# A change to a kernel

A Trainium2 kernel in Tile. Each change is traced through the code before it is run; then its result is given, and at the end why.

## The inputs

From the reference program:

~~~python
kernel_name = 'mk_gps_d4_gnn_r8_b511d7'
~~~

The reference program's inputs, by name, type and shape:

~~~text
x: float32 [512, 768]
src: int32 [8704]
dst: int32 [8704]
edge_attr_256: float32 [8704, 256]
edge_type_3: int32 [8704]
edge_type_4: int32 [8704]
L0_gnn_Wn: float32 [768, 768]
L0_gnn_bn: float32 [768]
L0_gnn_We: float32 [768, 256]
L0_gnn_be: float32 [768]
L0_gnn_W1: float32 [3, 768, 1536]
L0_gnn_b1: float32 [3, 768]
L0_gnn_ln_g: float32 [3, 768]
L0_gnn_ln_b: float32 [3, 768]
L0_gnn_W2: float32 [3, 768, 768]
L0_gnn_b2: float32 [3, 768]
L0_gnn_Wqkv: float32 [2304, 768]
L0_gnn_bqkv: float32 [2304]
L0_gnn_Wo: float32 [768, 768]
L0_gnn_bo: float32 [768]
L0_mix_qkv_w: float32 [2304, 768]
L0_mix_qkv_b: float32 [2304]
L0_mix_proj_w: float32 [768, 768]
L0_mix_proj_b: float32 [768]
L0_mix_rf: float32 [256, 96]
L0_ffn_Ws: float32 [768, 8]
L0_ffn_bs: float32 [8]
L0_ffn_W1: float32 [8, 768, 384]
L0_ffn_b1: float32 [8, 384]
L0_ffn_W2: float32 [8, 384, 768]
L0_ffn_b2: float32 [8, 768]
L1_gnn_W1: float32 [3, 768, 768]
L1_gnn_q1: float32 [768, 4]
L1_gnn_k1: float32 [768, 4]
L1_gnn_b1: float32 [768]
L1_gnn_W2: float32 [3, 768, 768]
L1_gnn_q2: float32 [768, 1]
L1_gnn_k2: float32 [768, 1]
L1_gnn_b2: float32 [768]
L1_mix_W_qkv: float32 [768, 2304]
L1_mix_W_proj: float32 [768, 768]
L1_mix_b_proj: float32 [768]
L1_mix_gamma: float32 [768]
L1_mix_beta: float32 [768]
L1_mix_random_features: float32 [256, 64]
L1_ffn_in_weight: float32 [384, 768]
L1_ffn_in_bias: float32 [384]
L1_ffn_out_weight: float32 [384, 768]
L2_gnn_W1: float32 [4, 768, 768]
L2_gnn_root1: float32 [768, 768]
L2_gnn_b1: float32 [768]
L2_gnn_W2: float32 [4, 768, 768]
L2_gnn_root2: float32 [768, 768]
L2_gnn_b2: float32 [768]
L2_gnn_W3: float32 [4, 768, 768]
L2_gnn_root3: float32 [768, 768]
L2_gnn_b3: float32 [768]
L2_mix_w_qkv: float32 [768, 2304]
L2_mix_w_proj: float32 [768, 768]
L2_mix_b_proj: float32 [768]
L2_ffn_Wg: float32 [768, 8]
L2_ffn_W1: float32 [8, 768, 384]
L2_ffn_b1: float32 [8, 384]
L2_ffn_W2: float32 [8, 384, 768]
L2_ffn_b2: float32 [8, 768]
L3_gnn_W_fc: float32 [64, 64]
L3_gnn_attn_l: float32 [12, 64]
L3_gnn_attn_r: float32 [12, 64]
L3_gnn_W_res: float32 [64, 64]
L3_mix_w_qkv: float32 [768, 2304]
L3_mix_w_proj: float32 [768, 768]
L3_mix_b_proj: float32 [768]
L3_ffn_gate_weight: float32 [16, 768]
L3_ffn_Wg: float32 [16, 3072, 768]
L3_ffn_Wu: float32 [16, 3072, 768]
L3_ffn_Wd: float32 [16, 768, 3072]
L3_ffn_Ws_g: float32 [1536, 768]
L3_ffn_Ws_u: float32 [1536, 768]
L3_ffn_Ws_d: float32 [768, 1536]
~~~

## The kernel

This version passes the check below. Parts that the changes do not touch are left out, as marked.

~~~python
from contextlib import ExitStack, nullcontext
import numpy as np
import concourse.bass as bass
import concourse.tile as tile
from concourse import mybir
from concourse._compat import with_exitstack
from concourse.masks import make_identity
F32 = mybir.dt.float32
BF16 = mybir.dt.bfloat16
F32R = mybir.dt.float32r
I16 = mybir.dt.int16
I32 = mybir.dt.int32
# ... lines 13 to 18 left out
P = 128
N = 512
NT = N // P
D = 768
KC = D // P
HW = 384
# ... lines 25 to 37 left out
HB = P // 2
# ... lines 39 to 66 left out
def _layout(i):
# ... lines 68 to 84 left out
    a["g0_bo"] = np.ascontiguousarray(i["L0_gnn_bo"][None])
# ... lines 86 to 92 left out
    a["m0_wqkv"] = _qkv(i["L0_mix_qkv_w"].T)
    a["m0_wp"] = _blocks(i["L0_mix_proj_w"].T)
    a["m0_bv"] = np.ascontiguousarray(i["L0_mix_qkv_b"][None, 2 * D :])
    a["m0_bp"] = np.ascontiguousarray(i["L0_mix_proj_b"][None])
# ... lines 97 to 112 left out
    a["m1_wp"] = _blocks(i["L1_mix_W_proj"])
    a["m1_bp"] = np.ascontiguousarray(i["L1_mix_b_proj"][None])
# ... lines 115 to 124 left out
    for m, n in (("m2", "L2_mix"), ("m3", "L3_mix")):
        a[m + "_wqkv"] = _blocks(i[n + "_w_qkv"])
        a[m + "_wp"] = _blocks(i[n + "_w_proj"])
        a[m + "_bp"] = np.ascontiguousarray(i[n + "_b_proj"][None])
# ... lines 129 to 142 left out
    at, off = {}, 0
    for n, m in cols.items():
        at[n] = (off, m.shape[1])
# ... lines 146 to 148 left out
class Net:
    def __init__(self, ctx, tc, dram, at, out):
        self.tc, self.nc, self.d, self.at, self.out = tc, tc.nc, dram, at, out
# ... lines 152 to 159 left out
        self.rowp = self.cr.enter_context(tc.tile_pool(name="rowp", bufs=2, side="right"))
# ... lines 161 to 169 left out
        nc.gpsimd.iota(self.io, pattern=[[1, N]], base=0, channel_multiplier=0)
        nc.gpsimd.dma_start(self.x, dram["x"].rearrange("(t p) d -> p t d", p=P))
        nc.gpsimd.dma_start(self.cols, dram["cols"])
# ... lines 173 to 181 stand in the diff
        self.ones = keep.tile([P, P], F32, name="ones")
        nc.gpsimd.memset(self.ones, 1.0)
        self.eps = keep.tile([P, 1], F32, name="eps")
# ... lines 185 to 211 left out
    def col(self, name, k=0, n=1, parts=P):
        o, w = self.at[name]
        assert k + n <= w
        return self.cols[:parts, o + k : o + k + n]
    def copy(self, out, in_):
        self.turn ^= 1
        if self.turn:
            self.nc.vector.tensor_copy(out, in_)
        else:
            self.nc.scalar.copy(out, in_)
    def w(self, ap, pool=None):
        parts, n = ap.shape
        t = (pool or self.wp).tile([P, WB], F32, tag="w", name="w")
        with self.tc.issue_after(self.fed) if self.early else nullcontext():
            i = self.nc.sync.dma_start(t[:parts, :n], ap)
        self.early = max(self.early - 1, 0)
        if self.gate is not None:
# ... lines 229 to 233 left out
        return t
    def wk(self, ap, pool=None):
        return self.w(ap, pool).rearrange("p (k n) -> p k n", k=KC)
# ... lines 237 to 253 stand in the diff
        sub(rest, row, out[:n])
        copies[1](mid, rest)
        sub(out[64 : 64 + n], rest, mid)
        copies[2](out[32 : 32 + n], mid)
    @property
    def copies(self):
        return [self.nc.scalar.copy] * 3
    def spread(self, j):
        return self.sel[:, j : j + 1].to_broadcast([96, P])
    def bcast(self, pool, ap, name):
        t = pool.tile([P, D], F32, name=name)
        self.nc.gpsimd.dma_start(t, bass.AP(tensor=ap.tensor, offset=ap.offset, ap=[[0, P], [1, D]]))
        return t
    def fm(self, blocks, xT, done, nbs=None):
        for nb in range(blocks.shape[0]) if nbs is None else nbs:
            ws = [self.wk(blocks[nb, kb]) for kb in range(blocks.shape[1])]
            for f in range(3):
                p = self.ps()
                self.acc(p, [(ws[k // KC][:, k % KC, f * P : (f + 1) * P], xT[k]) for k in range(len(xT))])
                done(nb * 3 + f, p)
    def fm3(self, blocks, ops, done, nbs, pool, bias=None):
        for nb in nbs:
            w = self.wk(blocks[nb, 0])
            for f in range(3):
# ... lines 278 to 281 left out
                rest = pool.tile([P, N], F32, name="rest") if pool else self.rest()
                if bias is None:
                    self.nc.scalar.activation(rest, q, AF.Copy, scale=-1.0 / TIMES)
# ... lines 285 to 300 stand in the diff
            i = self.nc.tensor.matmul(out, a, b, start=n == 0, stop=n == len(pairs) - 1)
        return i
    def narrow(self, w, xs):
        p = self.ps()
        for k in range(KC):
            g = 32 * (k % 4)
            self.nc.tensor.matmul(p[g : g + 32], w[:, k, :], xs[k], start=k < 4, stop=k + 4 >= KC)
# ... lines 308 to 327 left out
    def to_fm_last(self, x, out):
# ... lines 329 to 335 left out
        with self.tc.issue_after(self.scaled):
            for f in (2, 5):
                nc.vector.tensor_copy(out[:, f, :cut], ps[f][:, :cut])
        for f in range(0, KC, 3):
# ... lines 340 to 345 left out
            else:
                with self.tc.issue_after(i.ins):
                    i = nc.scalar.copy(*at)
        return i.ins
    def to_tm(self, xT, done):
        for t in range(NT):
            for nb in range(2):
                p = self.ps()
                for f in range(3):
                    self.tr(p[:, f * P : (f + 1) * P], xT[:, nb * 3 + f, t * P : (t + 1) * P])
                done(t, nb, p[:, :HW])
    def chunks(self, xT):
        return [xT[:, k, :] for k in range(xT.shape[1])]
# ... lines 359 to 372 left out
    def add_x(self, t, nb, p):
        xs = self.x[:, t, nb * HW : (nb + 1) * HW]
        self.nc.vector.tensor_add(xs, xs, p)
    def add_x_stats(self, t, nb, p):
        at = slice(nb * HW, (nb + 1) * HW)
        self.add_x(t, nb, p)
# ... lines 379 to 396 left out
    def edges(self, one, raw, worths):
# ... lines 398 to 403 left out
        for n, terms in enumerate(worths):
            for m, (e, u, v) in enumerate(terms):
                to = add if m else worth[:, n, :]
# ... lines 407 to 410 left out
    def counts(self, AT, EFT, deg, tmp, ones, meanwhile, then):
# ... lines 412 to 416 left out
        with ExitStack() as c:
            one = c.enter_context(tc.tile_pool(name="c_one", bufs=1))
            ep = c.enter_context(tc.tile_pool(name="c_e", bufs=8))
            sp = c.enter_context(tc.tile_pool(name="c_s", bufs=6))
# ... lines 421 to 442 left out
            def digits(k):
# ... lines 444 to 447 left out
                R = dg.tile([P, 3, N], BF16, name="R", bufs=1)
# ... lines 449 to 467 left out
            for j in range(EJ):
# ... lines 469 to 473 left out
                for b in _tiles(j, HB):
# ... lines 475 to 477 left out
                    to = sp.tile([P, 2, HB], BF16, name="to")
# ... lines 479 to 531 left out
    def counts_any(self, AT, EFT):
        nc, tc = self.nc, self.tc
        with ExitStack() as c:
            one = c.enter_context(tc.tile_pool(name="a_one", bufs=1))
            sp = c.enter_context(tc.tile_pool(name="a_s", bufs=1))
# ... lines 537 to 544 left out
            def finish(h, t, n, a1, b1, a0, b0):
# ... lines 546 to 554 left out
                R = res.tile([P, 3, N], I16, name="R")
# ... lines 556 to 560 left out
                nc.vector.scalar_tensor_tensor(b1, b1, 2 * OFF, b0, OP.add, OP.add)
                nc.scalar.copy(R[:, 1, :], b1)
                nc.vector.tensor_sub(a1, A, a1)
                nc.vector.tensor_sub(R[:, 2, :], a1, b1)
# ... lines 565 to 628 left out
    def mix0(self, xnT, checked, held, bv):
        nc, tc, d = self.nc, self.tc, self.d
        scale = 96 ** -0.5
        xs = self.chunks(xnT)
        with ExitStack() as outer, ExitStack() as c:
            attn = outer.enter_context(tc.tile_pool(name="m0_attn", bufs=1)).tile([P, NT, D], F32, name="attn")
            one = c.enter_context(tc.tile_pool(name="m0_one", bufs=1))
            two = c.enter_context(tc.tile_pool(name="m0_two", bufs=2))
# ... lines 637 to 639 left out
            half = one.tile([96, 32], F32, name="half")
            nc.gpsimd.memset(half, -0.5)
            v = one.tile([P, NT, 8, 97], F32, name="v")
# ... lines 643 to 650 stand in the diff
                qk = one.tile([97, 2, 4, N], F32, name="qk")
                for s, b in ((0, "m0_bq"), (1, "m0_bk")):
                    self.heads(d["m0_wqkv"][2 * s + g, 0], xs, qk[:96, s], b, g, scale)
                    sq = []
                    for h in range(4):
                        sq.append(two.tile([96, N], F32, name="sq", bufs=4))
                        nc.scalar.activation(sq[h], qk[:96, s, h, :], AF.Square)
# ... lines 658 to 660 left out
                    for h in range(4):
                        self.copy(qk[96:97, s, h, :], p[32 * h : 32 * h + 1])
                    if g + s == 0:
                        checked()
                for h in range(4):
                    hh = g * 4 + h
                    fk = two.tile([P, NT, 256], F32, name="fk")
                    for u in range(2):
                        p = self.ps()
                        for t in range(2):
                            at = slice((2 * u + t) * P, (2 * u + t + 1) * P)
                            self.acc(p[:, t * 256 : (t + 1) * 256], [(qk[:, 1, h, at], rf)])
                        nc.scalar.activation(fk[:, 2 * u : 2 * u + 2, :], p.rearrange("p (t m) -> p t m", t=2), AF.Exp)
                    fq = two.tile([P, 2, N], F32, name="fq")
                    for m in range(2):
                        p = self.ps()
                        self.acc(p, [(rf[:, m * P : (m + 1) * P], qk[:, 0, h, :])])
# ... lines 678 to 693 left out
                    with ExitStack() as e:
                        for i in loads if hh == 6 else ():
                            e.enter_context(tc.issue_after(i.ins))
# ... lines 697 to 702 left out
            aT = outer.enter_context(tc.tile_pool(name="m0_aT", bufs=1)).tile([P, KC, N], F32, name="aT")
            self.to_fm(attn, aT)
            with tc.issue_after(self.after):
                self.rest_of_mix = self.in_units(aT, xnT)
                next(self.rest_of_mix)
            self.operands(ops, lambda k: (xnT[:, k, :], self.rest(), None))
            for k in range(KC):
# ... lines 710 to 723 stand in the diff
    def heads(self, block, xs, out, b, g, scale):
        w = self.wk(block)
        for i in range(3):
            p = self.ps()
            self.acc(p, [(w[:, k, i * P : (i + 1) * P], xs[k]) for k in range(KC)])
            bias = self.col(b, 3 * g + i)
            for to, at in ((out[:, i, :], slice(0, 96)), (out[32 * i : 32 * i + 32, 3, :], slice(96, P))):
                self.nc.vector.tensor_scalar(to, p[at], bias[at], scale, OP.add, OP.mult)
    def project(self, c, attn, m, done=None, aT=None):
# ... lines 733 to 739 stand in the diff
            one = c.enter_context(tc.tile_pool(name="g0_one", bufs=1))
            parts = one.tile([P, NT, 2, D], F32R, tag="parts", name="parts")
            EFP = self.features(one, EFT, deg)
            def split(t, nb, v):
                at = slice(nb * HW, (nb + 1) * HW)
                nc.scalar.copy(parts[:, t, 0, at], v)
                nc.vector.tensor_sub(parts[:, t, 1, at], v, parts[:, t, 0, at].bitcast(F32))
# ... lines 747 to 754 left out
            for l in range(3):
                slices = self.sliced([d["g0_w1"][l][nb, kb] for kb in range(2) for nb in range(2)])
                ready = [next(slices) for _ in range(2)]
                def product(n, done=None):
                    first = [(0, k) for k in range(KC - 1)] + [(1, k) for k in range(KC - 2)]
                    last = [(0, KC - 1), (1, KC - 2), (1, KC - 1)]
                    for os in ((0, 1), (2,), (3,), (4,), (5,)):
                        ws, tops = [], [self.ps() for _ in os]
                        for _ in os:
                            ready.append(next(slices, None))
                            ws.append(ready.pop(0))
                        def top(pairs):
                            for w, p in zip(ws, tops):
                                for i, k in pairs:
                                    nc.tensor.matmul(p, w[:, i, k], ops[:, i, k, :], start=i + k == 0, stop=i + k == KC)
                        def rest():
                            for o, w in zip(os, ws):
# ... lines 772 to 787 left out
                        if done:
                            done(os[-1])
                product(0)
                def gathered(f):
                    p = self.ps()
                    at = slice(f * P, (f + 1) * P)
                    self.acc(p, [(parts[:, t, i, at], AT[:, t, :]) for t in range(NT) for i in range(2)])
# ... lines 795 to 797 left out
                both = one.tile([P, 2, KC, N], F32, tag="parts", name="both")
                h, hT = both[:, 0].rearrange("p k n -> p (k n)").rearrange("p (t d) -> p t d", t=NT), both[:, 1]
                seconds = []
                def turned(nb):
                    for t in range(NT):
# ... lines 803 to 809 left out
                        else:
                            seconds.append(p[:, :HW])
                    return i.ins
                def done(o):
                    if o == 4:
                        turned(0)
                product(1, done)
# ... lines 817 to 821 left out
                for _ in range(2):
                    with tc.issue_after(last):
                        last = next(self.rest_of_mix)
                for f in range(KC):
                    p = self.ps()
                    for t in range(NT):
                        with tc.issue_after(last):
# ... lines 829 to 831 left out
                self.fm(d["g0_w2"][l], self.chunks(hT),
                        lambda f, p: nc.vector.scalar_tensor_tensor(
                            nodesT[:, f, :], p, self.col("g0_b2", l * KC + f), nodesT[:, f, :], OP.add, OP.add))
                if l < 2:
                    parts = one.tile([P, NT, 2, D], F32R, tag="parts", name="parts")
                    self.operands(ops, lambda k: (nodesT[:, k, :], self.rest(), None))
                    self.to_tm_halves(nodesT, split)
                else:
                    self.to_tm(nodesT, self.add_x)
    def gnn0_any(self, nodesT, xnT, ops, EFT):
        nc, tc, d = self.nc, self.tc, self.d
        with ExitStack() as c:
# ... lines 844 to 859 left out
            self.fm(d["g0_wn"], self.chunks(xnT),
                    lambda f, p: nc.vector.tensor_scalar(nodesT[:, f, :], p, self.col("g0_bn", f), None, OP.add))
            self.to_tm(nodesT, put_nodes)
# ... lines 863 to 876 stand in the diff
                        for t in range(NT):
                            self.tr(p[:, t * P : (t + 1) * P], h[:, t, f * P : (f + 1) * P])
                        nc.scalar.activation(hT[:, f, :], p, AF.Relu, bias=self.col("g0_lb", l * KC + f),
                                             scale=self.col("g0_lg", l * KC + f))
                    self.fm(d["g0_w2"][l], self.chunks(hT),
# ... lines 882 to 885 left out
    def attention0(self, nodesT, bv):
        nc, tc, d = self.nc, self.tc, self.d
        ns = self.chunks(nodesT)
        with ExitStack() as c:
            att = c.enter_context(tc.tile_pool(name="g0_att", bufs=1))
            two = c.enter_context(tc.tile_pool(name="g0_two", bufs=2))
            with tc.issue_after(self.after):
                self.padded(self.wq1, 1, 4)
# ... lines 894 to 901 stand in the diff
                    self.heads(d["g0_wqkv"][2 * s + g, 0], ns, qk[:, s], b, g, scale)
                for h in range(4):
# ... lines 904 to 906 left out
                    for t in range(NT):
                        p = self.ps()
                        self.acc(p, [(qk[:, 0, h, t * P : (t + 1) * P], qk[:, 1, h, :])])
# ... lines 910 to 924 left out
                    if h < 3:
                        self.copy(aT[:96, 3 * g + h, :], p[:96])
# ... lines 927 to 933 stand in the diff
        with ExitStack() as c:
            one = c.enter_context(tc.tile_pool(name=f + "_one", bufs=1))
            two = c.enter_context(tc.tile_pool(name=f + "_two", bufs=2))
# ... lines 937 to 945 left out
            xs = self.chunks(xnT)
            p = self.narrow(wg, xs)
            loT = one.tile([P, N], F32, name="loT")
            if bs is None:
# ... lines 950 to 956 left out
            if fill:
                with tc.issue_after(last):
# ... lines 959 to 972 left out
            with tc.issue_after(last):
                self.acc(p[:, :32], [(self.lower, gf)])
                last = self.acc(p[:, 32:64], [(self.onesb, gf)]).ins
            if fill:
                with tc.issue_after(last):
# ... lines 978 to 989 left out
            which = one.tile([P, NB, 1], F32, name="which")
# ... lines 991 to 993 left out
            nc.vector.tensor_reduce(which, over, AX.X, OP.add)
            rows = one.tile([P, NB], I32, name="rows")
            nc.vector.tensor_scalar(rows, which[:, :, 0], float(P), self.me, OP.mult, OP.add)
            beg = one.tile([P, E], F32, name="beg")
            nc.vector.tensor_sub(beg, end, bl)
            at = one.tile([P, NT, E], F32, name="at")
# ... lines 1000 to 1011 left out
            slot = one.tile([P, NT], I32, name="slot")
            nc.vector.tensor_mul(slot, behind[:, :, 0], left[:, :, 0])
# ... lines 1014 to 1021 left out
            with tc.issue_after(last):
# ... lines 1023 to 1027 left out
            if fill:
                with tc.issue_after(last):
# ... lines 1030 to 1035 left out
            with tc.issue_after(placed):
                nc.vector.tensor_tensor(own, self.io8[:, None, :].to_broadcast([P, NB, E]),
                                        which.to_broadcast([P, NB, E]), OP.is_equal)
            b1 = one.tile([P, NB, 3, E], F32, name="b1")
            nc.vector.tensor_mul(b1, own[:, :, None, :].to_broadcast([P, NB, 3, E]),
                                 self.col(f + "_b1", 0, 3 * E).rearrange("p (e k) -> p k e", e=E)[:, None, :, :]
                                 .to_broadcast([P, NB, 3, E]))
            bias = one.tile([P, NB, 3, 1], F32, name="bias")
            nc.vector.tensor_reduce(bias, b1, AX.X, OP.add)
# ... lines 1045 to 1051 left out
            gT = one.tile([8, N], F32, name="gT")
# ... lines 1053 to 1055 left out
            nc.vector.tensor_copy(gT, p[:8])
# ... lines 1057 to 1064 left out
            diag = one.tile([P, 2, P], F32, name="diag")
            for t in range(2):
                nc.vector.tensor_scalar(diag[:, t, :], self.ident, left[:, 2 + t, :], None, OP.mult)
# ... lines 1068 to 1074 stand in the diff
                return t, nc.gpsimd.indirect_dma_start(
                    out=t, out_offset=None, in_=table.rearrange("e p n -> (e p) n"),
                    in_offset=bass.IndirectOffsetOnAxis(ap=rows[:, i : i + 1], axis=0))
            def gather(i):
                xb = two.tile([P, D], F32, name="xb", bufs=3)
                return xb, nc.gpsimd.indirect_dma_start(
                    out=xb, out_offset=None, in_=there, in_offset=bass.IndirectOffsetOnAxis(ap=who[:, i : i + 1], axis=0))
            W1, W2 = d[f + "_w1"], d[f + "_w2"]
            sent = None
            def send(fn, *args):
                nonlocal sent
                with tc.issue_after(sent) if sent else nullcontext():
# ... lines 1087 to 1132 left out
            for i in range(NA - 1):
# ... lines 1134 to 1138 left out
                after = send(pick, W2, i + 1)
# ... lines 1140 to 1145 left out
                w2 = after
# ... lines 1147 to 1153 left out
            for t in range(NT):
                ys.append(two.tile([P, D], F32, name="yb", bufs=NT))
                i = nc.gpsimd.indirect_dma_start(out=ys[t], out_offset=None, in_=back,
                                                 in_offset=bass.IndirectOffsetOnAxis(ap=slot[:, t : t + 1], axis=0))
# ... lines 1158 to 1218 left out
    def edge_softmax(self, c, qk, qk3, R, H, name):
        nc = self.nc
        one = c.enter_context(self.tc.tile_pool(name=name + "_es1", bufs=1))
        two = c.enter_context(self.tc.tile_pool(name=name + "_es2", bufs=2))
# ... lines 1223 to 1225 left out
        mid = one.tile([2 * R * H, N], BF16, name="mid")
# ... lines 1227 to 1256 left out
    def edge_rows(self, one, two, q, k, k2, top, rows, mid, R, H):
# ... lines 1258 to 1281 left out
        self.parts(rows, p[:n], rest[:n], mid, self.copies, nc.vector.tensor_sub)
    def mix1(self, aT, xnT):
        nc, tc, d = self.nc, self.tc, self.d
        xs = self.chunks(xnT)
        with ExitStack() as c:
            one = c.enter_context(tc.tile_pool(name="m1_one", bufs=1))
            two = c.enter_context(tc.tile_pool(name="m1_two", bufs=2))
# ... lines 1289 to 1295 left out
            def put_v(t, nb, p):
                h = (nb - 4) * 6
                self.copy(v[:, t, h : h + 6, :64], p.rearrange("p (h d) -> p h d", h=6))
            self.tm(d["m1_wqkv"], xs, put_v, nbs=(4, 5))
            for g in range(2):
                ext = one.tile([P, 2, 6, N], F32, name="ext")
                for s in range(2):
# ... lines 1303 to 1308 left out
                    self.fm(d["m1_wqkv"], xs, put, nbs=(2 * s + g,))
# ... lines 1310 to 1339 left out
            self.to_fm(attn, aT)
    def mix1_end(self, c, y, aT):
        nc, d = self.nc, self.d
        one = c.enter_context(self.tc.tile_pool(name="m1_end", bufs=1, side="right"))
        ga = self.bcast(one, d["m1_ga"], "ga")
        be = self.bcast(one, d["m1_be"], "be")
        for t in range(NT):
            nc.gpsimd.tensor_add(self.x[:, t, :], self.x[:, t, :], be)
# ... lines 1348 to 1354 stand in the diff
            nc.gpsimd.tensor_add(self.x[:, t, :], self.x[:, t, :], y[:, t, :])
    def padded(self, wq, l, H):
# ... lines 1357 to 1360 left out
    def fold(self, wq, l, H):
        nc, d = self.nc, self.d
        def products(vt, ps, kb, js, ws):
            for j in js:
                for nb in range(2):
                    for r in range(3):
                        i = nc.tensor.matmul(ps[nb][32 * r : 32 * r + 32, :HW], wq[:, 3 * kb + j, :],
                                             ws[r][:, j, nb * HW : (nb + 1) * HW],
# ... lines 1369 to 1373 left out
        def in_parts(temp):
            vt = temp.tile([96, D], F32, name="vt")
            ps, ws = [], []
            def part(n):
                if n == 0:
                    ps.extend(self.ps() for _ in range(2))
                if n < 2:
                    ws.append([self.wr(d[f"g1_t{l}"][r, n]) for r in range(3)])
                kb = n // 2
                return products(vt, ps, kb, ((0,), (1, 2), (0, 1, 2))[n], ws[kb])
# ... lines 1384 to 1392 left out
    def rgat(self, xT, l, H, V, C, done, between=None):
        nc, tc, d = self.nc, self.tc, self.d
        F, J = D // H, 6 * H
        with ExitStack() as c:
# ... lines 1397 to 1399 left out
            qk = one.tile([P, NT, 3, 2 * H], F32, name="qk")
# ... lines 1401 to 1403 left out
            mp = c.enter_context(tc.tile_pool(name=f"g1_{l}m", bufs=2))
            masks = []
            for r in range(3):
                masks.append(mp.tile([P, NT, N], BF16, name="mask"))
                nc.gpsimd.dma_start(masks[r], self.M16[r])
            most, ready, head, mid = self.edge_softmax(c, qk, qk3, 3, H, f"g1_{l}")
            BUFS = 12 if H == 1 else 10
            pt = c.enter_context(tc.tile_pool(name=f"g1_{l}p", bufs=BUFS))
            p = self.narrow(V, self.chunks(xT))
# ... lines 1413 to 1415 left out
            def side():
                p = self.ps()
                self.acc(p[:J], [(self.fours[:, :J], qkT)])
                nc.scalar.copy(qk.rearrange("p t r h -> p t (r h)"), self.narrow_tm(qkT, J))
                self.parts(qk3, p[:J], qkT[:J], mid, self.copies, nc.vector.tensor_sub)
# ... lines 1421 to 1428 left out
                while len(made) < BUFS:
                    for _ in range(2):
                        made.append(next(tiles))
                    yield
            beside = side()
            for r in range(3):
# ... lines 1435 to 1439 left out
                self.tm(d[f"g1_w{l}"][r], self.chunks(xT), put)
# ... lines 1441 to 1460 left out
            else:
                parts = [(HW, D + 1), (0, HW)]
# ... lines 1463 to 1475 left out
    def gnn1(self, V1, xnT):
        nc, tc, d = self.nc, self.tc, self.d
        with ExitStack() as c:
# ... lines 1479 to 1483 left out
            b1 = self.bcast(one, d["g1_b1"], "bias")
# ... lines 1485 to 1494 left out
            def put(t, o, p, z):
                at = slice(o, o + p.shape[1])
                nc.vector.scalar_tensor_tensor(h[:, t, at], p, z, b1[:, at], OP.mult, OP.add)
# ... lines 1498 to 1514 left out
            b2 = self.bcast(one, d["g1_b2"], "bias")
            for t in range(NT):
                nc.gpsimd.tensor_add(self.x[:, t, :], self.x[:, t, :], b2)
            def put2(t, o, p, z):
                xs = self.x[:, t, o : o + p.shape[1]]
                nc.vector.scalar_tensor_tensor(xs, p, z, xs, OP.mult, OP.add)
            self.rgat(hT, 2, 1, V2, C, put2)
    def ffn1(self):
        nc, tc, d = self.nc, self.tc, self.d
        with tc.tile_pool(name="f1", bufs=1) as one:
# ... lines 1525 to 1534 left out
            for t in range(NT):
                for nb in range(2):
# ... lines 1537 to 1539 left out
                    self.add_x(t, nb, p[:, :HW])
    def mix2(self, xnT, ops):
        nc, tc, d = self.nc, self.tc, self.d
        xs = self.chunks(xnT)
        with ExitStack() as c:
            one = c.enter_context(tc.tile_pool(name="m2_one", bufs=1))
            two = c.enter_context(tc.tile_pool(name="m2_two", bufs=2))
# ... lines 1547 to 1558 left out
            self.tm(d["m2_wqkv"], xs, lambda t, nb, p: elu1(k[:, t, (nb - 2) * HW : (nb - 1) * HW], p), nbs=(2, 3))
            self.tm(d["m2_wqkv"], xs, lambda t, nb, p: self.copy(
                v[:, t, (nb - 4) * 3 : (nb - 3) * 3, :P], p.rearrange("p (f d) -> p f d", f=3)), nbs=(4, 5))
            def put_q(f, p, q):
                e = two.tile([P, N], F32, name="e")
                nc.vector.scalar_tensor_tensor(qT[:, f, :], p, 1.0 + 1.0 / TIMES, q, OP.mult, OP.add)
                nc.vector.tensor_scalar(e, qT[:, f, :], 0.0, None, OP.min)
# ... lines 1566 to 1571 stand in the diff
                p = self.ps()
                self.acc(p[:, : P + 1], [(k[:, t, f * P : (f + 1) * P], v[:, t, f, :]) for t in range(NT)])
                for a in range(2):
# ... lines 1575 to 1585 left out
            self.project(c, attn, "m2", aT=k.rearrange("p t d -> p (t d)").rearrange("p (f n) -> p f n", f=KC))
# ... lines 1587 to 1593 left out
    def operands(self, ops, source):
        nc, tc, begun = self.nc, self.tc, []
        for k in range(KC + 2):
            if k < KC:
# ... lines 1598 to 1600 left out
                begun.append((low, i))
            if k > 1:
                top, x, dif = (ops[:, i, k - 2, :] for i in range(3))
                with tc.issue_after(begun[min(k - 1, KC - 1)][1]):
                    nc.scalar.activation(x, begun[k - 2][0], AF.Copy, scale=TIMES)
                with tc.issue_after(turned) if turned else nullcontext():
                    nc.vector.tensor_sub(dif, top.bitcast(F32), x.bitcast(F32))
        return turned
    def rest(self):
        return self.rowp.tile([P, N], F32, tag="row", name="low")
# ... lines 1611 to 1619 left out
    def sliced(self, blocks):
        w = self.wk(blocks[0])
        for i in range(len(blocks)):
            for f in range(3):
                yield self.thirds(w, f)
                if f == 0 and i + 1 < len(blocks):
                    after = self.wk(blocks[i + 1])
            w = after
    def to_tm_halves(self, xT, done, halves=range(2)):
        for nb in halves:
            for t in range(NT):
                p = self.ps()
                for f in range(3):
                    self.tr(p[:, f * P : (f + 1) * P], xT[:, nb * 3 + f, t * P : (t + 1) * P])
                done(t, nb, p[:, :HW])
    def gnn2_small(self, xn, xnT, ops):
        nc, tc, d = self.nc, self.tc, self.d
        with ExitStack() as c:
# ... lines 1638 to 1640 left out
            parts = one.tile([P, NT, 2, D], F32R, name="parts")
# ... lines 1642 to 1646 left out
            def split(t, nb, v):
                at = slice(nb * HW, (nb + 1) * HW)
                nc.scalar.copy(parts[:, t, 0, at], v)
                nc.vector.tensor_sub(parts[:, t, 1, at], v, parts[:, t, 0, at].bitcast(F32))
            for l in range(3):
# ... lines 1652 to 1655 left out
                def product(n):
                    def part(o, w, pairs):
                        for i, k in pairs:
# ... lines 1659 to 1673 left out
                    for os in ((0, 1), (2,), (3,), (4,), (5,)):
                        ws = []
# ... lines 1676 to 1717 left out
    def gnn2_any(self, xn, xnT):
        nc, tc, d = self.nc, self.tc, self.d
        with ExitStack() as c:
            one = c.enter_context(tc.tile_pool(name="g2_one", bufs=1))
            two = c.enter_context(tc.tile_pool(name="g2_two", bufs=2))
# ... lines 1723 to 1727 left out
            for l in range(3):
                outs = [self.ps() for _ in range(KC)]
                def product(blocks, xT, first, last):
                    for nb in range(2):
                        w = self.wk(blocks[nb, 0])
                        for f in range(3):
                            for k in range(KC):
                                nc.tensor.matmul(outs[nb * 3 + f], w[:, k, f * P : (f + 1) * P], xT[:, k, :],
                                                 start=first and k == 0, stop=last and k == KC - 1)
                def gather(r):
                    aT = two.tile([P, KC, N], F32, name="aT", bufs=1)
                    for f in range(KC):
# ... lines 1740 to 1742 left out
                        nc.vector.tensor_mul(aT[:, f, :], inv[:, r, :], p)
                    return aT
# ... lines 1745 to 1762 left out
    def last_two(self, xn, xnT, out, V):
        nc, tc, d = self.nc, self.tc, self.d
        there = self.dp.tile([N, D], F32, name="f3_there")
        xs = self.chunks(xnT)
        with ExitStack() as c:
            one = c.enter_context(tc.tile_pool(name="m3_one", bufs=1))
            two = c.enter_context(tc.tile_pool(name="m3_two", bufs=2))
# ... lines 1770 to 1772 left out
            qk = one.tile([P, 2, KC, N], F32, name="qk")
# ... lines 1774 to 1777 left out
            def put(f, p):
                a, f = divmod(f, KC)
                if a == 2:
                    nc.vector.tensor_mul(qk[:, 0, f, :], qk[:, 0, f, :], p)
                else:
                    nc.scalar.activation(qk[:, a, f, :], p, AF.Identity, accum_out=s[:, 0, a, f : f + 1])
# ... lines 1784 to 1787 left out
            self.fm(d["m3_wqkv"], xs, put, nbs=(0, 1, 2, 3))
# ... lines 1789 to 1795 left out
            for f in range(KC):
                q, k = qk[:, 0, f, :], qk[:, 1, f, :]
                nc.scalar.activation(k, k, AF.Copy, scale=rn[:, 1, f : f + 1])
                nc.vector.scalar_tensor_tensor(q, q, f0[:, f : f + 1], k, OP.mult, OP.mult)
                nc.gpsimd.tensor_mul(q, q, k)
# ... lines 1801 to 1813 stand in the diff
                if over:
                    while len(ready) <= t:
                        u = len(ready)
                        self.norm1(self.x, out, u)
                        nc.gpsimd.dma_start(there[u * P : (u + 1) * P, :], out[:, u, :])
                        ready.append(t)
            assert over
        return there
    def fold3(self, one):
        nc, d = self.nc, self.d
        H = 12
# ... lines 1825 to 1839 left out
    def gnn3(self, c, xnT, V):
        nc, tc, d = self.nc, self.tc, self.d
        H, E = 12, 64
        one = c.enter_context(tc.tile_pool(name="g3_one", bufs=1))
        two = c.enter_context(tc.tile_pool(name="g3_two", bufs=2))
# ... lines 1845 to 1858 left out
        qk = one.tile([P, NT, 1, 2 * H], F32, name="qk")
        qk3 = one.tile([96, N], BF16, name="qk3")
        nc.gpsimd.memset(qk3, 0.0)
        most, ready, head, mid = self.edge_softmax(c, qk, qk3, 1, H, "g3")
        pt = c.enter_context(tc.tile_pool(name="g3_pt", bufs=10))
        p = self.narrow(V, self.chunks(xnT))
        nc.scalar.copy(qkT, p)
        for t in range(NT):
# ... lines 1867 to 1873 left out
            if t == 0:
                q = self.ps()
                self.acc(q[: 2 * H], [(self.fours[:, : 2 * H], qkT)])
                nc.scalar.copy(qk[:, :, 0, :], self.narrow_tm(qkT, 2 * H))
                self.parts(qk3, q[: 2 * H], qkT[: 2 * H], mid, self.copies, nc.vector.tensor_sub)
# ... lines 1879 to 1897 left out
        def add(at, ag):
            xs = self.x[:, :, at]
            nc.vector.scalar_tensor_tensor(xs, ag, 0.0, xs, OP.max, OP.add)
        held, sums = None, None
        for h in range(H):
            ws = []
# ... lines 1904 to 1911 left out
        after = gather(H - 1, held)
# ... lines 1913 to 1915 left out
    def ffn3(self, xnT, gate, there, turned):
        nc, tc, d = self.nc, self.tc, self.d
        NX, CAP = 16, 64
        with ExitStack() as c:
            late = c.enter_context(tc.tile_pool(name="f3_late", bufs=2))
            two = c.enter_context(tc.tile_pool(name="f3_two", bufs=2))
            one = c.enter_context(tc.tile_pool(name="f3_one", bufs=1))
            tail = c.enter_context(tc.tile_pool(name="f3_m", bufs=2))
            sp = c.enter_context(tc.tile_pool(name="f3_s", bufs=5))
# ... lines 1925 to 1938 left out
            above = one.tile([P, NT, NX], F32, name="above")
            counted = one.tile([P, 2, NT, 3], F32, name="counted")
            nc.gpsimd.memset(counted, 0.0)
            before = one.tile([P, P], BF16, name="before")
# ... lines 1943 to 2091 left out
            for q in range(1, 8):
                i = 8 * (q - 1)
                beside[i].append((rank, 2 * q))
                beside[i + 1].append((rank, 2 * q + 1))
                beside[i + 2] += [(choose, q), (fetch, q)]
                beside[i + 5].append((turn, q))
            for q in range(8):
                beside[8 * q + 4].append((way, q))
                if q < 7:
                    for t in range(NT):
                        beside[8 * q + 8 + t].append((back, q, t))
# ... lines 2103 to 2112 left out
            with tc.issue_after(last.ins):
                last = shared(0, 0)
            choose(0)
            with tc.issue_after(last.ins):
                last = shared(0, 1, lambda: fetch(0))
            with tc.issue_after(last.ins):
# ... lines 2119 to 2122 left out
            for i, (q, n) in enumerate(steps):
# ... lines 2124 to 2127 left out
                ws = up_w(*steps[i + 1]) if i + 1 < len(steps) else None
                wd = down_w(q, n)
                after = up(*steps[i + 1], ws) if i + 1 < len(steps) else None
                down(q, n, held, wd, po)
                held = after
# ... lines 2133 to 2141 left out
def tile_net(ctx, tc, dram, at, out, only=ALL):
    net = Net(ctx, tc, dram, at, out)
    nc = tc.nc
    def normed(pool):
        xn = pool.tile([P, NT, D], F32, name="xn")
        xnT = pool.tile([P, KC, N], F32, name="xnT")
        net.norm(net.x, xn)
        net.to_fm(xn, xnT)
        return xn, xnT
    with ExitStack() as ck, ExitStack() as c0:
# ... lines 2152 to 2158 left out
        with tc.tile_pool(name="L0", bufs=1) as pool:
            right = ExitStack()
            xn = right.enter_context(tc.tile_pool(name="L0n", bufs=1, side="right")).tile([P, NT, D], F32, name="xn")
            xnT = pool.tile([P, KC, N], F32, name="xnT")
# ... lines 2163 to 2169 stand in the diff
                        nc.vector.bn_stats(net.stats[:, t, h, :], net.x[:, t, h * HW : (h + 1) * HW])
                    mv, r = net.norm_from(net.stats, t)
                    nc.scalar.activation(xn[:, t, :], net.x[:, t, :], AF.Identity, bias=mv, scale=r)
            checked = net.counts(AT, EFT, deg, tmp, ones, meanwhile(), lambda: net.to_fm(xn, xnT))
# ... lines 2174 to 2185 stand in the diff
        net.attention0(nodesT, bv0)
    with tc.tile_pool(name="L1", bufs=1) as pool, ExitStack() as keep:
        right = keep.enter_context(tc.tile_pool(name="L1n", bufs=1, side="right"))
        xn = right.tile([P, NT, D], F32, name="xn")
        xnT = pool.tile([P, KC, N], F32, name="xnT")
        in_parts, turn = net.fold(net.wq1, 1, 4)
        vt, part = in_parts(right)
        net.moe("f0", AF.Gelu, xn, xnT, net.gate_of(right, "f0_wg"), "f0_bs", fill=part)
        right = keep.enter_context(tc.tile_pool(name="L1a", bufs=1, side="right"))
        aT = right.tile([P, KC, N], F32, name="aT")
        V1 = pool.tile([P, KC, 32], F32, name="V1")
        nc.gpsimd.memset(V1, 0.0)
        net.to_fm(xn, xnT)
        turn(V1, vt)
        net.mix1(aT, xnT)
        with ExitStack() as e:
            net.mix1_end(e, xn, aT)
        keep.close()
        net.gnn1(V1, xnT)
    if "ffn1" in only:
        net.ffn1()
    with tc.tile_pool(name="L2", bufs=1) as pool:
        xn, xnT = normed(pool)
        ops = pool.tile([P, 3, KC, N], F32R, name="ops")
        if "mix2" in only:
            net.mix2(xnT, ops)
        if "gnn2" in only:
            net.gnn2(xn, xnT, ops)
    with tc.tile_pool(name="f3_x", bufs=1) as last:
        xnT = last.tile([P, KC, N], F32, name="xnT")
        gate = net.gate_of(last, "f3_gw")
        with tc.tile_pool(name="f3_n", bufs=1) as p2:
            xn = p2.tile([P, NT, D], F32, name="xn")
            V, folded = net.fold3(p2)
            net.moe("f2", AF.Silu, xn, xnT, net.gate_of(p2, "f2_wg"), later=folded, known=True)
            there = net.last_two(xn, xnT, xn, V)
            turned = net.to_fm_last(xn, xnT)
        net.ffn3(xnT, gate, there, turned)
def build(arrays, at, only=ALL):
# ... lines 2225 to 2227 left out
    for name, a in arrays.items():
        maps[f"in_{name}_dram"] = a
        dram[name] = nc.dram_tensor(f"in_{name}_dram", a.shape, mybir.dt.from_np(a.dtype), kind="ExternalInput").ap()
# ... lines 2231 to 2236 left out
    arrays, at = _layout({k: np.asarray(v) for k, v in inputs.items()})
# ... lines 2238 to 2240 left out
~~~

## The check

Each version is built for the chip and then run in the instruction-level simulator with its race detector on. The run must end, and the outputs must be finite and agree with the reference within bounds. A version can fail by a data race, a semaphore race, a deadlock, NaN or inf, wrong values, a read of memory that it has not written, or a refusal by the build. The simulator fills memory that was never written with NaN and refuses most reads of bytes that still belong to an earlier tile. Tile gives a tile its slot at its first write; tiles of one tag take their slots in the order in which the code first writes them, while other ready work may be reordered; a deadlock over slots is found when the kernel is built.

## Change 1, to the kernel above

~~~diff
--- before.py
+++ after.py
@@ -173,9 +173,6 @@
         self.ident = keep.tile([P, P], F32, name="ident")
         make_identity(nc, self.ident)
         self.sel = keep.tile([96, 32], BF16, name="sel")
-        self.bias3 = self.rowp.tile([96, 2, D], BF16, name="bias3", bufs=1)
-        nc.gpsimd.memset(self.bias3, 0.0)
-        self.which = 0
         self.fours = keep.tile([P, 32], F32, name="fours")
         for i in range(4):
             nc.gpsimd.tensor_copy(self.fours[32 * i : 32 * i + 32, :], self.ident[32 * i : 32 * i + 32, 32 * i : 32 * i + 32])
@@ -237,17 +234,18 @@
     def wr(self, ap, pool=None):
         return self.w(ap, pool).rearrange("p (k n) -> p k n", k=3)
     def row(self, ap, n=D, parts=1):
-        t = self.rowp.tile([8, D], F32, tag="row", name="row")
+        t = self.rowp.tile([P, D], F32, tag="row", name="row")
         self.nc.gpsimd.dma_start(t[:parts, :n], ap)
         return t
-    def bias(self, ap, n=D, copies=None, sub=None):
-        t = self.row(ap, n)
-        mid = self.rowp.tile([1, D], BF16, name="mid", bufs=1)
-        self.which ^= 1
-        out = self.bias3[:, self.which, :n]
-        self.parts(out, t[:1, :n], t[:1, :n], mid[:, :n], copies or [self.nc.gpsimd.tensor_copy] * 3,
-                   sub or self.nc.gpsimd.tensor_sub)
-        return out
+    def wide(self, ap):
+        t = self.rowp.tile([P, D], F32, tag="row", name="wide")
+        self.nc.gpsimd.dma_start(t, bass.AP(tensor=ap.tensor, offset=ap.offset, ap=[[0, P], [1, D]]))
+        return t
+    def add_rows(self, to, *names):
+        for n in names:
+            b = self.wide(self.d[n])
+            for t in range(NT):
+                self.nc.gpsimd.tensor_add(to[:, t, :], to[:, t, :], b)
     def parts(self, out, row, rest, mid, copies, sub):
         n = row.shape[0]
         copies[0](out[:n], row)
@@ -285,16 +283,12 @@
                 else:
                     self.nc.scalar.activation(rest, q, AF.Identity, scale=-1.0 / TIMES, bias=self.col(bias, nb * 3 + f))
                 done(nb * 3 + f, p, rest)
-    def tm(self, blocks, xT, done, bias=None, nbs=None, bias_at=0):
+    def tm(self, blocks, xT, done, nbs=None):
         for nb in range(blocks.shape[0]) if nbs is None else nbs:
             ws = [self.wk(blocks[nb, kb]) for kb in range(blocks.shape[1])]
             for t in range(NT):
                 p = self.ps()
-                pairs = [(xT[k][:, t * P : (t + 1) * P], ws[k // KC][:, k % KC, :]) for k in range(len(xT))]
-                if bias is not None:
-                    o = nb * HW - bias_at
-                    pairs.append((self.spread(0), bias[:, o : o + HW]))
-                self.acc(p[:, :HW], pairs)
+                self.acc(p[:, :HW], [(xT[k][:, t * P : (t + 1) * P], ws[k // KC][:, k % KC, :]) for k in range(len(xT))])
                 done(t, nb, p[:, :HW])
     def acc(self, out, pairs):
         for n, (a, b) in enumerate(pairs):
@@ -643,8 +637,11 @@
             nc.gpsimd.memset(v[:, :, :, 96:97], 1.0)
             def put_v(t, nb, p):
                 h = (nb - 4) * 4
-                self.copy(v[:, t, h : h + 4, :96], p.rearrange("p (h d) -> p h d", h=4))
-            self.tm(d["m0_wqkv"], xs, put_v, bv, nbs=(4, 5), bias_at=2 * D)
+                nc.vector.tensor_add(v[:, t, h : h + 4, :96], p.rearrange("p (h d) -> p h d", h=4),
+                                     bv[:, h * 96 : (h + 4) * 96].rearrange("p (h d) -> p h d", h=4))
+            self.tm(d["m0_wqkv"], xs, put_v, nbs=(4, 5))
+            with tc.issue_after(self.after):
+                self.add_rows(self.x, "m0_bp", "g0_bo")
             for g in range(2):
                 if g:
                     loads, (self.wrong,) = nc.values_load_multi_w_load_instructions(self.big[:1], min_val=0, max_val=1)
@@ -710,14 +707,12 @@
                 nc.gpsimd.tensor_copy(xnT[:, k, :], aT[:, k, :])
         return ops
     def in_units(self, aT, later, first=0):
-        bias = self.bias(self.d["m0_bp"])
         for n in range(first, 8):
             nb, t = divmod(n, 4)
             if n < 2 or n % 2 == 0:
                 w = self.wk(self.d["m0_wp"][nb, 0])
             p = self.ps()
-            i = self.acc(p[:, :HW], [(aT[:, k, t * P : (t + 1) * P], w[:, k, :]) for k in range(KC)]
-                         + [(self.spread(0), bias[:, nb * HW : (nb + 1) * HW])])
+            i = self.acc(p[:, :HW], [(aT[:, k, t * P : (t + 1) * P], w[:, k, :]) for k in range(KC)])
             self.add_x(t, nb, p[:, :HW])
             aT = later
             yield i.ins
@@ -733,7 +728,7 @@
         if aT is None:
             aT = c.enter_context(self.tc.tile_pool(name=m + "_aT", bufs=1)).tile([P, KC, N], F32, name="aT")
         self.to_fm(attn, aT)
-        self.tm(self.d[m + "_wp"], self.chunks(aT), done or self.add_x, self.bias(self.d[m + "_bp"]))
+        self.tm(self.d[m + "_wp"], self.chunks(aT), done or self.add_x)
     def gnn0(self, nodesT, xnT, ops, AT, EFT, deg):
         nc, tc, d = self.nc, self.tc, self.d
         with ExitStack() as c:
@@ -863,14 +858,15 @@
             with tc.tile_pool(name="g0_l", bufs=1) as lp:
                 for l in range(3):
                     h = lp.tile([P, NT, D], F32, name="h")
+                    b1 = self.bcast(lp, d["g0_b1"][l : l + 1], "b1")
                     aggT = hT = xnT
                     for f in range(KC):
                         p = self.ps()
                         self.acc(p, [(nodes[:, t, f * P : (f + 1) * P], AT[:, t, :]) for t in range(NT)])
                         nc.vector.tensor_add(aggT[:, f, :], EFP[:, f, :], p)
                     self.tm(d["g0_w1"][l], self.chunks(nodesT) + self.chunks(aggT),
-                            lambda t, nb, p: self.copy(h[:, t, nb * HW : (nb + 1) * HW], p),
-                            self.bias(d["g0_b1"][l : l + 1]))
+                            lambda t, nb, p: nc.vector.tensor_add(h[:, t, nb * HW : (nb + 1) * HW], p,
+                                                                  b1[:, nb * HW : (nb + 1) * HW]))
                     self.norm(h, h)
                     for f in range(KC):
                         p = self.ps()
@@ -894,8 +890,8 @@
             masks = self.masks(c.enter_context(tc.tile_pool(name="mk", bufs=2)))
             v = att.tile([P, NT, D], F32, name="v")
             aT = att.tile([P, KC, N], F32, name="aT")
-            self.tm(d["g0_wqkv"], ns, lambda t, nb, p: self.copy(v[:, t, (nb - 4) * HW : (nb - 3) * HW], p),
-                    bv, nbs=(4, 5), bias_at=2 * D)
+            self.tm(d["g0_wqkv"], ns, lambda t, nb, p: nc.vector.tensor_add(
+                v[:, t, (nb - 4) * HW : (nb - 3) * HW], p, bv[:, (nb - 4) * HW : (nb - 3) * HW]), nbs=(4, 5))
             for g in range(2):
                 qk = att.tile([96, 2, 4, N], F32, name="qk")
                 for s, b, scale in ((0, "g0_bq", 96 ** -0.5), (1, "g0_bk", 1.0)):
@@ -927,7 +923,7 @@
                     else:
                         for i in range(3):
                             self.copy(aT[96:, 3 * g + i, :], p[32 * i : 32 * i + 32])
-            self.tm(d["g0_wo"], self.chunks(aT), self.add_x, self.bias(d["g0_bo"]))
+            self.tm(d["g0_wo"], self.chunks(aT), self.add_x)
     def moe(self, f, act, xn, xnT, wg, bs=None, fill=None, later=None, known=False):
         nc, tc, d = self.nc, self.tc, self.d
         E, NA, NB = 8, 9, NT + 7
@@ -1068,7 +1064,7 @@
             b2 = self.row(d[f + "_b2"], parts=8)
             def second_bias(t, nb):
                 p = self.ps()
-                self.acc(p[:, :HW], [(gT[:, t * P : (t + 1) * P], b2[:, nb * HW : (nb + 1) * HW])])
+                self.acc(p[:, :HW], [(gT[:, t * P : (t + 1) * P], b2[:8, nb * HW : (nb + 1) * HW])])
                 self.add_x(t, nb, p[:, :HW])
             def pick(table, i):
                 t = self.wp.tile([P, WB], F32, tag="w", name="w") if i < NA else two.tile([P, WB], F32, name="wm")
@@ -1348,7 +1344,8 @@
         def put_y(t, nb, p):
             at = slice(nb * HW, (nb + 1) * HW)
             nc.vector.tensor_add(y[:, t, at], y[:, t, at], p)
-        self.tm(d["m1_wp"], self.chunks(aT), put_y, self.bias(d["m1_bp"]))
+        self.add_rows(y, "m1_bp")
+        self.tm(d["m1_wp"], self.chunks(aT), put_y)
         self.norm(y, y)
         for t in range(NT):
             nc.vector.tensor_mul(y[:, t, :], y[:, t, :], ga)
@@ -1566,6 +1563,7 @@
                 nc.scalar.activation(e, e, AF.Exp)
                 nc.vector.scalar_tensor_tensor(qT[:, f, :], qT[:, f, :], 0.0, e, OP.max, OP.add)
             self.fm3(d["m2_wqkv"], ops, put_q, (0, 1), two)
+            self.add_rows(self.x, "m2_bp")
             kv = one.tile([P, KC, P + 2], F32, name="kv")
             nc.gpsimd.memset(kv, 0.0)
             for f in range(KC):
@@ -1801,13 +1799,12 @@
             self.fm(d["m3_wqkv"], xs, put, nbs=(4, 5))
             ws = [self.wk(d["m3_wp"][nb, 0]) for nb in range(2)]
             with tc.issue_after(self.picked):
-                bias = self.bias(d["m3_bp"])
+                self.add_rows(self.x, "m3_bp")
             ready = []
             for t in range(NT):
                 for nb in range(2):
                     p = self.ps()[:, :HW]
-                    self.acc(p, [(qk[:, 0, k, t * P : (t + 1) * P], ws[nb][:, k, :]) for k in range(KC)]
-                             + [(self.spread(0), bias[:, nb * HW : (nb + 1) * HW])])
+                    self.acc(p, [(qk[:, 0, k, t * P : (t + 1) * P], ws[nb][:, k, :]) for k in range(KC)])
                     self.add_x(t, nb, p)
                     for _ in range(2):
                         over = next(beside, True)
@@ -2163,7 +2160,7 @@
             bv = []
             def meanwhile():
                 net.constants()
-                bv.append(net.bias(net.d["m0_bv"], D, net.copies, nc.vector.tensor_sub))
+                bv.append(net.wide(net.d["m0_bv"]))
                 for t in range(NT):
                     yield
                     for h in range(2):
@@ -2174,12 +2171,9 @@
             right.close()
             nodesT = ck.enter_context(tc.tile_pool(name="L0k", bufs=1, side="right")).tile([P, KC, N], F32, name="nodesT")
             ops = net.mix0(xnT, checked, c0, bv[0])
-            bv0 = net.bias(net.d["g0_bv"])
-            slot = net.which
+            bv0 = net.wide(net.d["g0_bv"])
             with tc.If(net.wrong > 0) as cmp:
                 net.gnn0_any(nodesT, xnT, ops, EFT)
-                net.which = 1 - slot
-                net.bias(net.d["g0_bv"])
             with cmp.Else():
                 net.gnn0(nodesT, xnT, ops, AT, EFT, deg)
         c0.close()
~~~

### Trace

1. The diff, hunk by hunk.
- Init: `bias3`, its memset and `which` go.
- `row` makes `[P, D]` under tag "row"; `bias` goes; `wide` (tag "row", `[P, D]`) and `add_rows` arrive.
- `tm` loses its bias pair and `bias_at`.
- `mix0`: `put_v` adds `bv` on Vector; `m0_bp` and `g0_bo` are added into `self.x` on GpSimd.
- `in_units`, `project`: bias pairs go.
- `gnn0_any`: broadcast tile `b1` in pool `g0_l`, added in the lambda.
- `attention0`: `v` gets `bv` by a Vector add; `g0_bo` leaves the final `tm`.
- `moe`: `b2[:8, ...]`.
- `mix1_end`, `mix2`, `last_two`: `add_rows` of `m1_bp`, `m2_bp`, `m3_bp`.
- `tile_net`: `bv` and `bv0` come from `wide`; the rebuild in the If branch goes.

2. Space in `rowp`. Tag "row" took max(768*4, 512*4) = 3072 bytes per partition, two slots, 6144. The SBUF allocator reserves a tile's bytes on all partitions, so `[8, D]` to `[P, D]` adds nothing. `bias3` (2*768*2 = 3072) and `mid` (1536) go: 4608 freed. The new `b1` costs 3072 in `g0_l`, less than what is freed for the whole kernel. No growth anywhere.

3. `wide` DMA. `ap=[[0, P], [1, D]]` reads one DRAM row 128 times and writes each destination element once. `m0_bv` is `[None, 2 * D :]`, 768 long; `m0_bp`, `g0_bo`, `m1_bp`, `m2_bp`, `m3_bp` carry `[None]` too. All 128 partitions and 768 columns are written before any add. For `g0_b1[l : l + 1]`, `ap.offset` carries the row. The source repeats, which the Trainium skill's page "DMA: Bandwidth & Descriptors" allows for a source.

4. `put_v` in `mix0`. For nb=4, h=0: output `v[:, t, 0:4, :96]`, columns 0:384 of `bv`. For nb=5, h=4: columns 384:768. The product is `[P, 384]`, viewed as 4 by 96. One input is PSUM and the other SBUF, and the output is SBUF fp32; the Trainium skill's page "PSUM — Partial Sum Buffer" allows a Vector instruction one PSUM tensor input. Column 96 stays with its memset of 1.0. In `attention0`, nb=4 gives 0:384 and nb=5 gives 384:768. The `b1` lambda covers nb=0 and 1 in the same way.

5. Accumulation. `acc` sets `stop=n == len(pairs) - 1`. Without the bias pair `in_units` has 6 pairs, start at 0 and stop at 5. The g0_w1 product has 12 pairs. Every group still opens with start and closes with stop.

6. Is each bias still added exactly once? `m0_bp`: once in `mix0`, gone from `in_units`. `g0_bo`: once in `mix0`, gone from `attention0`. Both branches of the If reach `attention0`, and the add stands before the If, so neither branch doubles or drops it. `m2_bp`: `mix2` adds it to x; `project` there uses the default `add_x`. `m3_bp`: once before the `add_x` loop. `m1_bp`: `y` gets it, then `put_y` adds p, then `self.norm(y, y)`; the same sum is normalised.

7. Does anything read x between, expecting it without bias? In layer 0 the norm reads x in `meanwhile`, traced inside `counts`, before `mix0`. Later layer-0 uses visible are `add_x` sums. In `mix2` the norm came earlier through `normed`. In `last_two`, `norm1(self.x, out, u)` comes after the add and after row t's two `add_x` calls. Tile orders the GpSimd adds against the Vector adds on x by access history. GpSimd operands are x or y and `b`, all SBUF.

8. Slots of tag "row", two of them. First writes run: `bv` takes A; `m0_bp` takes B; `g0_bo` needs a free one. `bv`'s last reader is `put_v` at nb=5, t=3, which depends on weights and `xs` and not on `g0_bo`; B is freed after four GpSimd adds. The lows of `operands` follow.

9. Is one slot enough while `bv0` is held? `bv0` takes a slot before the If and is last read in `attention0`. Inside `gnn0`, `operands(... self.rest() ...)` makes six lows through the one other slot. In code order low 2 is made before `nc.scalar.activation(x, begun[k - 2][0], ...)` reads low 0. The question is whether low 0's read can be tied behind low 1's write.

10. The edge on that read is `issue_after(begun[min(k - 1, KC - 1)][1])`, which binds only instructions on the same engine as that instruction. The read is on Scalar. If the begun instruction is the Scalar copy making the top part, it needs no low slot: low 0 written, top 1 copied, x 0 read, slot free, low 1 written, on to low 5. If it is a Vector subtraction, the edge does not bind the Scalar read at all. The other edge puts `dif` behind `turned`; `dif` reads top and x, not low, so it holds no slot. Lines 1598 to 1600, which make the instruction, are left out, but a Scalar instruction writing low itself is the only shape that would close a cycle, and the printed lines do not show it.

11. `add_rows` nests `b` per name: `m0_bp`'s four adds are traced before `g0_bo`'s DMA, so neither name needs both slots. In `moe`, `b2` is held for the expert phase; `m3_bp` comes in `last_two` after it, with `bv0` long released.

12. `with tc.issue_after(self.after)` now stands earlier in `mix0` than its first old use. Where `self.after` is set is left out. Work before it in the trace includes `counts`. If it names a GpSimd instruction of `counts`, the adds queue behind it and no cycle arises, since `counts` does not read these rows. The printed lines show nothing setting it between.

13. `bv` is made in `meanwhile`, consumed in `counts`; its DMA is on the GpSimd queue and its consumers are traced later. `bv[0]` exists when `mix0` is called, because `meanwhile` also makes all of `xn`, which `to_fm` needs.

14. If and Else. `bv0` is written before the If and neither branch writes it under any name. The old branch rebuilt `bias3` since its toggles overwrote the halves; that hazard leaves with `which`. `b1` in `lp` has one buffer: layer l+1's DMA waits for layer l's eight Vector adds, which depend on nothing later.

15. `b2`: rows 0 to 7 are written by `t[:parts, :n]` with parts=8, and the matmul reads `b2[:8]` against `gT` of 8 partitions. K matches, and no unwritten row is read. Other callers of `row` and any remaining callers of `bias` would be in left-out lines.

16. Weighing. Shapes, single addition of each bias, written bytes and space all close. The riskiest new access is the long-held `bv0` in a two-slot tag shared with `operands`; it is closed by the Scalar read of low k-2, which frees the single remaining slot without needing the next low. The forecast is a pass, with remaining doubt over the slot cycle and over where `self.after` is set.

Verdict before the run: it passes the check (chance of passing: 77 in 100).

### Result

The version deadlocked.

~~~text
DeadlockException: Deadlock detected!
Tile low_5528 (needed by I-1908, BassTileConditionalBlock from kernel.py::2175) is waiting for a slot of tag 'row' of pool 'rowp' (bufs=2); only 1 of that tag's slots is held (by wide_1906), but this control-flow block can't start until as many are free as its body uses.
If the tiles on a line above must be live at the same time, raise bufs= for their tag or give some of them another tag.
  line 2232, in kernel: nc, maps = build(arrays, at)
  line 2226, in build: with tile.TileContext(nc) as tc:
~~~

## Trying a fix

The message says that the conditional block at line 2175, needed by `I-1908`, cannot start. Its body uses tag 'row' of 'rowp' (bufs=2), here for `low_5528`, and one slot is held by `wide_1906`. That tile is `bv0`: `net.wide` writes it before `tc.If`, and its only reader is `attention0`, after both branches. The body's lows from `self.rest()` claim both slots, so only one of two is free, and the slot can come free only after the block that waits for it. Steps 9 and 10 followed single lows, but the block cannot start until as many slots are free as its body uses. The change set this off with `bv0 = net.wide(...)`; the old result lay in `bias3`. A repair must hold no 'row' tile across the If. Loading `bv0` after it does so without space; bufs=3 could let the body claim three.

~~~diff
--- before.py
+++ after.py
@@ -2172,5 +2172,4 @@
             nodesT = ck.enter_context(tc.tile_pool(name="L0k", bufs=1, side="right")).tile([P, KC, N], F32, name="nodesT")
             ops = net.mix0(xnT, checked, c0, bv[0])
-            bv0 = net.wide(net.d["g0_bv"])
             with tc.If(net.wrong > 0) as cmp:
                 net.gnn0_any(nodesT, xnT, ops, EFT)
@@ -2178,4 +2177,5 @@
                 net.gnn0(nodesT, xnT, ops, AT, EFT, deg)
         c0.close()
+        bv0 = net.wide(net.d["g0_bv"])
         net.attention0(nodesT, bv0)
     with tc.tile_pool(name="L1", bufs=1) as pool, ExitStack() as keep:
~~~

At the If the earlier 'row' tiles, `bv`, the two of `add_rows` and the six lows of `mix0`, all have their last readers before the block, so both slots can come free. `bv0` then takes one slot after it, and its readers in `attention0` need no further row. No space is added. The remaining risk is a second fault that this build error hid, likely over `self.after` or `self.picked`, whose settings are left out; a pass is expected. Chance of passing: 83 in 100.

The patched version passed the check.

The pass confirms that moving the load of `bv0` behind both branches lifts the wait; with the failed build, in which one free slot was too few, it puts the body's use at two slots under `bufs=2`. It does not test `bufs=3`, and the patched version was not run on a chip. That a repair "must hold no 'row' tile across the If" is stricter than the rule: a tile may be held there where the free slots still cover what the body uses. The patch cures the fault and keeps every addition of the change, but gives up starting that load before the block. The cause has the conditional block "needed by `I-1908`"; the message makes `I-1908` the block, which needs `low_5528`.

## Why change 1 failed

A `tc.If` block is scheduled as a discrete unit, so the slots of a tag that it uses for tiles first written in its body must all be free before it starts; the message states this for tag 'row'. A tile written before the block and read only by work that must come after it keeps its slot throughout. Before the change, `bias` held a "row" tile only while splitting it, and the value that lived across the block lay in `bias3`, which was not of that tag.

On a chip. The build stops while the instructions are being ordered, so no program exists and nothing reaches a chip.

The trace in hindsight. Steps 9 and 10 went wrong. Step 9 asked the right question, "Is one slot enough while `bv0` is held?". Step 10 answered it by recycling: "low 0 written, top 1 copied, x 0 read, slot free, low 1 written". That looked only at slots inside the `tc.If` body, not at how many must be free before the block starts. Its claim that a Scalar instruction writing `low` was "the only shape that would close a cycle" is therefore false: the wait is at the start of the block, whichever engine that instruction runs on. Step 14 looked at the If and checked only writes to `bv0`, not its slot across the block. Step 16 carried the error on.

The printed code gave the warning: two slots in `rowp`, one tag in both `wide` and `rest`, the write of `bv0` above the `If` and its read below, and `operands` making `low` k before it reads `low` k-2. Two slots wanted by the body plus one held makes three. The patched version makes that sum two, since `bv0` takes its slot after the block.

To carry over. When a change keeps a tile of a shared tag live across a `tc.If` block, add the slots the body uses of that tag to those held over it and compare with `bufs`. Slots that the body would free as it runs do not help it to start: the slots, at most `bufs`, that it uses for tiles first written inside it must all be free beforehand.
